# A change to a kernel

A Trainium2 kernel in raw Bass. Each change is traced through the code before it is run; then its result is given, and at the end why.

## The inputs

From the reference program:

~~~python
kernel_name = 'mk_seq_postln_d1_jaxref_r8_8f351b'
~~~

The reference program's inputs, by name, type and shape:

~~~text
L0_attn_x: float32 [8, 512, 128]
L0_attn_Wq: float32 [128, 1024]
L0_attn_Wk: float32 [128, 1024]
L0_attn_Wv: float32 [128, 1024]
L0_attn_Wo: float32 [1024, 128]
L0_attn_null_k: float32 [1, 16, 1, 64]
L0_attn_null_v: float32 [1, 16, 1, 64]
L0_attn_logit_scale: float32 [16]
L0_ffn_wg: float32 [32, 128]
L0_ffn_w1: float32 [32, 128, 128]
L0_ffn_w2: float32 [32, 128, 128]
L0_ffn_w3: float32 [32, 128, 128]
L0_ffn_sw1: float32 [128, 128]
L0_ffn_sw2: float32 [128, 128]
L0_ffn_sw3: float32 [128, 128]
~~~

## The kernel

This version passes the check below. Parts that the changes do not touch are left out, as marked.

~~~python
from contextlib import ExitStack
import concourse.bass as bass
from concourse import mybir
F32 = mybir.dt.float32
F16 = mybir.dt.float16
BF16 = mybir.dt.bfloat16
I32 = mybir.dt.int32
U32 = mybir.dt.uint32
ALU = mybir.AluOpType
ACT = mybir.ActivationFunctionType
AX = mybir.AxisListType.X
NB, T, C, H, D = 8, 512, 128, 16, 64
E, TOPK, NG = 32, 4, 8
N = NB * T
CAP = int(1.25 * N * TOPK / E)
NT = N // 128
ROW = 130
FAR = 1 << 20
EPS = 1e-5
NEG = -1e30
OFF = [0, 512, 1024, 896]
LEN = [512, 384, 256, 128]
SEGS = [(0, 512, [0]), (512, 512, [1, 3]), (1024, 256, [2])]
LM = 7
PBUF = 3
PSPLIT = 896
class Count:
    def __init__(self, sem):
        self.sem = sem
        self.n = 0
class Queue:
    def __init__(self):
        self.todo = []
        self.seen = {}
    def wait(self, *marks):
        for mark in marks:
            if mark is None:
                continue
            count, value = mark
            if self.seen.get(id(count), 0) < value:
                self.seen[id(count)] = value
                self.todo.append(lambda e, s=count.sem, v=value: e.wait_ge(s, v))
    def do(self, fn, count=None, by=1):
        if count is None:
            self.todo.append(fn)
            return None
        count.n += by
        self.todo.append(lambda e, s=count.sem: fn(e).then_inc(s, by))
        return (count, count.n)
    def dma(self, fn, count):
        return self.do(fn, count, 16)
    def emit(self, e):
        for fn in self.todo:
            fn(e)
def build(nc, x, Wq, Wk, Wv, Wo, null_k, null_v, logit_scale, wg, w1, w2, w3, sw1, sw2, sw3, out):
    ctx = ExitStack()
    with ctx:
        def sb(name, shape, dt):
            return ctx.enter_context(nc.sbuf_tensor(name, shape, dt))
        def count(name):
            return Count(ctx.enter_context(nc.semaphore(name)))
        xe = nc.dram_tensor("xe_rows", (E * CAP, ROW), F32, kind="Internal").ap()
        y4 = nc.dram_tensor("y_rows", (N * TOPK, C), F32, kind="Internal").ap()
        x1t_d = nc.dram_tensor("x1_t", (C, N), F32, kind="Internal").ap()
# ... lines 65 to 68 left out
        KH = sb("KH", [128, 2, 512], F16)
        KL = sb("KL", [128, 2, 512], F16)
        QH = sb("QH", [128, 2, 512], F16)
        QL = sb("QL", [128, 2, 512], F16)
        VH = sb("VH", [128, 2, 4, 4, 65], F16)
        VL = sb("VL", [128, 2, 4, 4, 64], F16)
        PF = sb("PF", [128, PBUF, 1280], F32)
        PH = sb("PH", [128, PBUF, 1280], F16)
        PL = sb("PL", [128, PBUF, 1280], F16)
        Y = sb("Y", [128, 2, 4, 256], F32)
        R = sb("R", [128, 2, 4, 16], F32)
        BIG = sb("BIG", [128, 2816], F32)
        YT = BIG[:, 0:1024].rearrange("p (a n) -> p a n", a=2)
        RT = sb("RT", [16, 512], F32)
        WQH = sb("WQH", [128, 1024], F16)
        WQL = sb("WQL", [128, 1024], F16)
        WKH = sb("WKH", [128, 1024], F16)
        WKL = sb("WKL", [128, 1024], F16)
        WVH = sb("WVH", [128, 1024], F16)
        WVL = sb("WVL", [128, 1024], F16)
        UH = sb("UH", [128, 16], F16)
        UL = sb("UL", [128, 16], F16)
        WO = sb("WO", [128, 8, 128], F32)
        NVO = sb("NVO", [16, 128], F32)
        WGT = sb("WGT", [128, 32], F32)
        SW = sb("SW", [128, 3, 128], F32)
        X = sb("X", [128, 4, 128], F32)
        XR = sb("XR", [128, 4, 128], F32)
        XH = sb("XH", [128, 2, 512], F16)
        XL = sb("XL", [128, 2, 512], F16)
        X1 = sb("X1", [128, NT, 128], F32)
        X1T = sb("X1T", [128, 512], F32)
        PAY = sb("PAY", [128, 4, 4, ROW], F32)
        M0 = sb("M0", [128, 512], F32)
        JUNK = sb("JUNK", [128, 2, 512], F16)
        IDF = sb("IDF", [128, 128], F32)
        ID16 = sb("ID16", [128, 128], F16)
        NID16 = sb("NID16", [128, 128], F16)
        LT = sb("LT", [128, 128], BF16)
        ONES = sb("ONES", [128, 128], BF16)
        NS = sb("NS", [128, 2, 4, 16], F32)
        MXV = sb("MXV", [128, 2, 4, 4], F32)
        MM = sb("MM", [128, 2, 4, 4], F32)
        NG16 = sb("NG16", [128, 2, 4, 4], F16)
        NMD = sb("NMD", [128, 2, 4, 4], F32)
        PN = sb("PN", [128, 3, 4, 4], F32)
        MROW = sb("MROW", [4, 512], F16)
        D4 = sb("D4", [128, 2, 4], F32)
        RD = sb("RD", [128, 2, 4], F32)
        XA = sb("XA", [128, 2, 4, 128], F32)
        ST6 = sb("ST6", [128, 4, 6], F32)
        MV = sb("MV", [128, 4, 2], F32)
        VE = sb("VE", [128, 4], F32)
        RS = sb("RS", [128, 4], F32)
        MHALF = sb("MHALF", [128, 4], F32)
        IO8 = sb("IO8", [128, 8, 4], F32)
        IO32 = sb("IO32", [128, 4, 32], F32)
        LG = sb("LG", [128, 4, 32], F32)
        LMX = sb("LMX", [128, 4], F32)
        EX = sb("EX", [128, 4, 32], F32)
        SM = sb("SM", [128, 4], F32)
        RSM = sb("RSM", [128, 4], F32)
        SC = sb("SC", [128, 4, 32], F32)
        GM = sb("GM", [128, 4, 8], F32)
        G8 = sb("G8", [128, 4, 8], F32)
        GI = sb("GI", [128, 4, 8], U32)
        GIF = sb("GIF", [128, 4, 4], F32)
        EQ = sb("EQ", [128, 4, 8, 4], F32)
        KEEP = sb("KEEP", [128, 4, 8], F32)
        KM1 = sb("KM1", [128, 4, 8], F32)
        MS1 = EX
        MS = sb("MS", [128, 4, 32], F32)
        V8 = sb("V8", [128, 4, 8], F32)
        I8 = sb("I8", [128, 4, 8], U32)
        IF = sb("IF", [128, 4, 4], F32)
        SW4 = sb("SW4", [128, 4], F32)
        SWE = sb("SWE", [128, 4], F32)
        RW = sb("RW", [128, 4], F32)
        OH = sb("OH", [128, 4, 4, 32], BF16)
        MASK = sb("MASK", [128, 4, 32], BF16)
        BASE = sb("BASE", [128, 2, 32], F32)
        POS = sb("POS", [128, 4, 32], F32)
        PO = sb("PO", [128, 4, 4, 32], F32)
        PK = sb("PK", [128, 4, 4], F32)
        OV = sb("OV", [128, 4, 4], F32)
        DF = sb("DF", [128, 4, 4], F32)
        DEST = sb("DEST", [128, 4, 4], I32)
        LS = sb("LS", [128, 3, 16], F32)
        SB2 = sb("SB2", [128, 2, 44], F32)
        PS = ctx.enter_context(nc.psum_tensor("PS", [128, 8, 512], F32))
        STG16 = BIG[0:16, 2560:2816]
        spare = BIG[:, 2048:2560]
        NKB, NVB = spare[:, 0:128], spare[:, 128:256]
        WGS = spare[0:32, 256:384]
        NKC = STG16[:, 0:256].rearrange("p (a b) -> p a b", a=2)
# ... lines 164 to 201 left out
        STG = X1[:, :, :].rearrange("p a b -> p (a b)")
# ... lines 203 to 224 left out
        def fill_rows(i):
            nonlocal filled
            sp.wait(fill)
            if i < E * CAP // 2048:
                filled = sp.dma(lambda e: e.dma_start(
                    xe[i * 2048:(i + 1) * 2048, :].rearrange("(p k) r -> p k r", p=128), pay_rows), c_fill)
            else:
                i -= E * CAP // 2048
                filled = sp.dma(lambda e: e.dma_start(
                    y4[i * 2048:(i + 1) * 2048, :].rearrange("(p k) r -> p k r", p=128), pay_rows[:, :, 0:128]), c_fill)
        MISC = PS[:, 7, :]
# ... lines 236 to 315 left out
        c_y = count("c_y")
# ... lines 317 to 323 left out
        mark = {}
        def get(key):
            return None if key[1] < 0 else mark[key]
        taken = False
        def pause(n):
            for _ in range(n):
                yield
        def take():
            nonlocal taken
            while taken:
                yield
            taken = True
        def release(*marks):
            nonlocal taken, misc_free
            taken = False
            misc_free = list(marks)
        def load_x(b):
            sp.wait(get(("xT_pe", b - 1)))
            x_ld[b] = sp.dma(lambda e: e.dma_start(X[:, :, :], x_b[b]), c_x)
# ... lines 343 to 374 left out
        def proj_qk(u, kind, pp):
            nonlocal pj_use
            b, g = divmod(u, 4)
            wh, wl, hi = (WKH, WKL, KH) if kind == "k" else (WQH, WQL, QH)
            cols = slice((2 * g + pp) * 128, (2 * g + pp + 1) * 128)
            k = pj_use % 2
            pj_use += 1
            pe.wait(*mark["xT", b], *weights[kind], *pj_free[k])
            for i, (ww, xx) in enumerate(((wh, XH), (wl, XH), (wh, XL))):
                a = pe.do(lambda e, ww=ww, xx=xx, i=i: e.matmul(PS[:, 5 + k, :], ww[:, cols], xx[:, b % 2, :],
                                                               start=(i == 0), stop=(i == 2)), c_pj)
            mark["pj"] = (k, a)
        def proj_qk_high(u, kind, pp):
            hi = KH if kind == "k" else QH
            k, a = mark["pj"]
            act.wait(a, get((kind + "dma", u - 1)))
            mark["hi"] = (k, act.do(lambda e: e.activation(hi[:, pp, :], PS[:, 5 + k, :], ACT.Copy), c_aj))
        def proj_qk_low(u, kind, pp):
            hi = KH if kind == "k" else QH
            k, h = mark["hi"]
            pe.wait(h)
            a = pe.do(lambda e: e.matmul(PS[:, 5 + k, :], NID16[:, :], hi[:, pp, :], start=False, stop=True,
                                         skip_group_check=True), c_pj)
            mark["lo"] = (k, h, a)
        def proj_qk_copy(u, kind, pp):
            hi, lo = (KH, KL) if kind == "k" else (QH, QL)
            k, h, a = mark["lo"]
            act.wait(a)
            l = act.do(lambda e: e.activation(lo[:, pp, :], PS[:, 5 + k, :], ACT.Copy), c_aj)
            pj_free[k] = (l,)
            if pp == 1:
                s = u % 4
                sp.wait(h, l, k2one, get(("st", 4 * (u - 4) + 3)))
                A, B = slice(0, 64), slice(64, 128)
                if kind == "k":
                    moves = ((K1, A, 0, KH, A), (K1, B, 0, KL, A), (K1, A, 1, KL, B), (K1, B, 1, KH, B),
                             (K2, A, 0, KH, A), (K2, B, 1, KH, B))
                    cc = c_k[s]
                else:
                    moves = ((Q1, A, 0, QH, A), (Q1, B, 0, QH, A), (Q1, A, 1, QH, B), (Q1, B, 1, QH, B),
                             (Q2, A, 0, QL, A), (Q2, B, 1, QL, B))
                    cc = c_q[s]
                for dst, dp, ab, src, sq in moves:
                    mark[kind + "dma", u] = sp.dma(lambda e, dst=dst, dp=dp, ab=ab, src=src, sq=sq: e.dma_start(
                        dst[dp, s, ab, :, :].rearrange("p a t -> p (a t)"),
                        src[sq, :, :].rearrange("p a t -> p (a t)")), cc)
        def proj_v(u, half):
# ... lines 422 to 427 left out
            for q in range(2):
                t = slice((2 * half + q) * 128, (2 * half + q + 1) * 128)
                for i, (xx, ww) in enumerate(((XH, WVH), (XH, WVL), (XL, WVH))):
                    a = pe.do(lambda e, q=q, t=t, xx=xx, ww=ww, i=i: e.matmul(
                        PS[:, 5 + k, q * 256:(q + 1) * 256], xx[:, b % 2, t], ww[:, cols],
                        start=(i == 0), stop=(i == 2)), c_pj)
            mark["vproj", u, half] = a
            vcopies.append((v_copy, (u, half, k, a)))
        def v_copy(u, half, k, a):
            src = PS[:, 5 + k, :].rearrange("p (q h d) -> p q h d", q=2, h=4)
            dst = VH[:, u % 2, 2 * half:2 * half + 2, :, 0:64]
            act.wait(a, get(("pv", 4 * (u - 2) + 3)))
            h = act.do(lambda e: e.activation(dst, src, ACT.Copy), c_aj)
            dve.wait(a, h)
            l = dve.do(lambda e: e.tensor_tensor(VL[:, u % 2, 2 * half:2 * half + 2, :, :], src, dst,
                                                 ALU.subtract), c_dj)
            mark["v", u, half] = (h, l)
            pj_free[k] = (h, l)
        mx_free = {0: None, 1: None}
        mx_use = 0
        ttrs = [None, None]
        def max_bank(n, part):
            nonlocal mx_use, ttrs
            u, j = divmod(n, 4)
            ab, pp = j % 2, j // 2
            s, bank = u % 4, 2 + mx_use % 2
            pe.wait(mx_free[mx_use % 2], mark["kdma", u], mark["qdma", u])
            tiles = ([(3, 0)], [(2, 0), (0, 384)], [(1, 0)])[part]
            for q, c0 in tiles:
                a = pe.do(lambda e, q=q, c0=c0: e.matmul(
                    PS[:, bank, c0:c0 + 128 * (q + 1)], Q1[:, s, ab, pp, q * 128:(q + 1) * 128],
                    K1[:, s, ab, pp, 0:128 * (q + 1)], start=True, stop=True), c_mx)
            dve.wait(a, consts, get(("mfin", u - 2)))
            for q, c0 in tiles:
                w = 128 * (q + 1)
                k = c_ttr.n % 2
                dve.wait(ttrs[0])
                t = dve.do(lambda e, q=q, c0=c0, w=w, k=k: e.tensor_tensor_reduce(
                    JUNK[:, k, 0:w], PS[:, bank, c0:c0 + w], M0[:, 512 - w:512], 1.0, -3e38,
                    ALU.add, ALU.max, MXV[:, u % 2, q, 2 * ab + pp:2 * ab + pp + 1]), c_ttr)
                ttrs = [ttrs[1], t]
            mx_free[mx_use % 2] = t
            mx_use += 1
            if part == 2:
                mark["max", n] = t
        def row_max(u):
            b, g = divmod(u, 4)
            s = u % 4
            ns = NS[:, b % 2, :, 4 * g:4 * g + 4].rearrange("p q (pp ab) -> p q ab pp", ab=2)
            four = lambda t: t[:, u % 2, :, :].rearrange("p q (ab pp) -> p q ab pp", ab=2)
            dve.wait(mark["max", 4 * u + 3], mark["ns", b])
            a = dve.do(lambda e: e.tensor_tensor(four(MM), four(MXV), ns, ALU.max), c_dr)
            mark["mfin", u] = a
            yield
            dve.wait(a, get(("mT", u - 2)))
            ng = dve.do(lambda e: e.tensor_scalar(NG16[:, u % 2, :, :], MM[:, u % 2, :, :], -1.0, None, ALU.mult), c_dr)
            yield
            dve.wait(ng, get(("pn", u - 2)))
            nm = dve.do(lambda e: e.tensor_tensor(four(NMD), four(NG16), ns, ALU.add), c_dr)
            yield
            yield from take()
            rows = MISC[0:4, 0:256].bitcast(F16)
            pe.wait(ng, *misc_free)
            for q in range(4):
                a = pe.do(lambda e, q=q: e.transpose(rows[:, q * 128:(q + 1) * 128], NG16[:, u % 2, q, :],
                                                     ID16[:, :]), c_pm)
            mark["mT", u] = a
            yield
            act.wait(a, get(("mdma", u - 1)))
            a = act.do(lambda e: e.activation(MROW[:, :], rows, ACT.Copy), c_am)
            release(a)
            sp.wait(a, k2one)
            for ab in range(2):
                for pp in range(2):
                    p = 64 * (1 - ab)
                    mark["mdma", u] = sp.dma(lambda e, ab=ab, pp=pp, p=p: e.dma_start(
                        Q2[p:p + 1, s, ab, pp, :], MROW[2 * ab + pp:2 * ab + pp + 1, :]), c_mrow)
            yield
            act.wait(nm, get(("y", 4 * (u - 3) + 3)))
            mark["pn", u] = act.do(lambda e: e.activation(PN[:, u % 3, :, :], NMD[:, u % 2, :, :], ACT.Exp), c_aj)
            yield
        st_free = {0: None, 1: None}
        st_use = 0
        def scores(n, seg):
            nonlocal st_use
            u, j = divmod(n, 4)
            ab, pp = j % 2, j // 2
            s, bank = u % 4, st_use % 2
            c0, w, keys = SEGS[seg]
            pe.wait(st_free[bank], mark["kdma", u], mark["qdma", u], mark["mdma", u])
            for i in keys:
                o = OFF[i] - c0
                for kk, qq, first in ((K1, Q1, True), (K2, Q2, False)):
                    a = pe.do(lambda e, i=i, o=o, kk=kk, qq=qq, first=first: e.matmul(
                        PS[:, bank, o:o + LEN[i]], kk[:, s, ab, pp, i * 128:(i + 1) * 128],
                        qq[:, s, ab, pp, i * 128:512], start=first, stop=not first), c_st)
            mark["st", n] = a
            act.wait(a, get(("hc", n - PBUF)), get(("lc", n - PBUF)), get(("lp", n - PBUF)))
            a = act.do(lambda e: e.activation(PF[:, n % PBUF, c0:c0 + w], PS[:, bank, 0:w], ACT.Exp), c_exp)
            st_free[bank] = a
            st_use += 1
            pool.wait(a)
            if seg == 1:
                d = PF[:, n % PBUF, 512:1280].rearrange("p (k c) -> p k c", k=2)[:, :, 0:128]
                mark["mask", n, 1] = pool.do(lambda e, d=d: e.affine_select(
                    out=d, in_=d, compare_op=ALU.is_ge, fill=0.0, base=0, pattern=[[0, 2], [1, 128]],
                    channel_multiplier=-1), c_mask)
            else:
                d = PF[:, n % PBUF, c0:c0 + 128]
                mark["mask", n, seg] = pool.do(lambda e, d=d: e.affine_select(
                    out=d, in_=d, compare_op=ALU.is_ge, fill=0.0, base=0, pattern=[[1, 128]],
                    channel_multiplier=-1), c_mask)
        def high_p(n):
            masks = [mark["mask", n, k] for k in range(3)]
            act.wait(*masks, get(("pv", n - PBUF)))
            mark["hc", n] = act.do(lambda e: e.activation(PH[:, n % PBUF, :], PF[:, n % PBUF, :], ACT.Copy), c_hc)
        def low_p(n):
            masks = [mark["mask", n, k] for k in range(3)]
            for eng, cc, c0, c1 in ((dve, c_lc, 0, PSPLIT), (pool, c_lp, PSPLIT, 1280)):
                eng.wait(*masks, mark["hc", n], get(("pv", n - PBUF)))
                a = eng.do(lambda e, c0=c0, c1=c1: e.tensor_tensor(
                    PL[:, n % PBUF, c0:c1], PF[:, n % PBUF, c0:c1], PH[:, n % PBUF, c0:c1], ALU.subtract), cc)
                mark["lc" if eng is dve else "lp", n] = a
        def values(n, qs):
            u, j = divmod(n, 4)
            ab, pp = j % 2, j // 2
            h = 2 * pp + ab
            bank = 4
            pe.wait(mark["hc", n], mark["lc", n], mark["lp", n], *mark["v", u, 0], *mark["v", u, 1], get(("y", n - 1)))
            for q in qs:
                for i in range(q + 1):
                    c0 = OFF[i] + 128 * (q - i)
                    p, vs = slice(c0, c0 + 128), u % 2
                    pe.do(lambda e, q=q, i=i, p=p, vs=vs: e.matmul(
                        PS[:, bank, q * 65:q * 65 + 65], PH[:, n % PBUF, p], VH[:, vs, i, h, :],
                        start=(i == 0), stop=False))
                    pe.do(lambda e, q=q, i=i, p=p, vs=vs: e.matmul(
                        PS[:, bank, q * 65:q * 65 + 64], PH[:, n % PBUF, p], VL[:, vs, i, h, :],
                        start=False, stop=False))
                    a = pe.do(lambda e, q=q, i=i, p=p, vs=vs: e.matmul(
                        PS[:, bank, q * 65:q * 65 + 65], PL[:, n % PBUF, p], VH[:, vs, i, h, :],
                        start=False, stop=(i == q)), c_pv)
            mark["pv", n] = a
        def take_y(n):
            u, j = divmod(n, 4)
            b, g = divmod(u, 4)
            ab, pp = j % 2, j // 2
            col, h = 2 * ab + pp, 2 * pp + ab
            acc = PS[:, 4, 0:260].rearrange("p (q d) -> p q d", q=4)
            pn = PN[:, u % 3, :, col]
            dve.wait(mark["pv", n], mark["pn", u], get(("rd", n - 2)))
            a = dve.do(lambda e: e.tensor_tensor(D4[:, n % 2, :], acc[:, :, 64], pn, ALU.add), c_y)
            yield
            dve.wait(a, get(("y", n - 2)))
            a = dve.do(lambda e: e.reciprocal(RD[:, n % 2, :], D4[:, n % 2, :]), c_y)
            mark["rd", n] = a
            yield
            dve.wait(a, get(("yT", u - 2)), get(("rT", b - 2)))
            mark["r", b] = dve.do(lambda e: e.tensor_tensor(R[:, b % 2, :, 4 * g + h], RD[:, n % 2, :], pn, ALU.mult), c_y)
            mark["y", n] = dve.do(lambda e: e.tensor_tensor(
                Y[:, u % 2, :, h * 64:(h + 1) * 64], acc[:, :, 0:64],
                RD[:, n % 2, :].unsqueeze(2).broadcast_to((128, 4, 64)), ALU.mult), c_y)
            yield
        def reload_x(b):
            sp.wait(get(("xa0", b - 1)))
            mark["xr", b] = sp.dma(lambda e: e.dma_start(XR[:, :, :], x_b[b]), c_xr)
        def unit_out(u):
            b, g = divmod(u, 4)
            s = b % 2
            for pp in range(2):
                yield from take()
                pe.wait(mark["y", 4 * u + 3], *misc_free)
                for q in range(4):
                    a = pe.do(lambda e, q=q, pp=pp: e.transpose(MISC[:, q * 128:(q + 1) * 128],
                                                         Y[:, u % 2, q, pp * 128:(pp + 1) * 128], IDF[:, :]), c_pm)
                mark["yT", u] = a
                yield
                act.wait(a, get(("wo", u - 1)))
                a = act.do(lambda e, pp=pp: e.activation(YT[:, pp, :], MISC, ACT.Copy), c_am)
                release(a)
                yield
            if g == 3:
                yield from take()
                pe.wait(mark["r", b], *misc_free)
                for q in range(4):
                    a = pe.do(lambda e, q=q: e.transpose(MISC[0:16, q * 128:(q + 1) * 128], R[:, s, q, :],
                                                         IDF[:, :]), c_pm)
                mark["rT", b] = a
                yield
                act.wait(a, get(("wo", u - 4)))
                a = act.do(lambda e: e.activation(RT[:, :], MISC[0:16, :], ACT.Copy), c_am)
                release(a)
                yield
            yield from take()
            pe.wait(nvo, l_wo, *misc_free)
            for q in range(4):
                o, t = MISC[:, q * 128:(q + 1) * 128], slice(q * 128, (q + 1) * 128)
                pe.do(lambda e, o=o, t=t: e.matmul(o, YT[:, 0, t], WO[:, 2 * g, :], start=True, stop=False))
                a = pe.do(lambda e, o=o, t=t: e.matmul(o, YT[:, 1, t], WO[:, 2 * g + 1, :],
                                                       start=False, stop=(g < 3)), c_pm)
                if g == 3:
                    a = pe.do(lambda e, o=o, t=t: e.matmul(o, RT[:, t], NVO[:, :], start=False, stop=True), c_pm)
                if q == 1:
                    yield
            mark["wo", u] = a
            yield
            dve.wait(a, mark["xr", b], get(("x1", b - 2)), get(("xa", u - 1)))
            a = dve.do(lambda e: e.tensor_tensor(
                XA[:, s, :, :].rearrange("p q c -> p (q c)"), MISC,
                (XR[:, :, :] if g == 0 else XA[:, s, :, :]).rearrange("p q c -> p (q c)"), ALU.add), c_dm)
            mark["xa", u] = a
            if g == 0:
                mark["xa0", b] = a
            release(a)
            yield
        def finish(b):
            s = b % 2
            def step(fn, *waits, cc=None):
                dve.wait(*waits)
                return dve.do(fn, cc or c_dv)
            while ("xa", 4 * b + 3) not in mark:
                yield
# ... lines 650 to 656 left out
            pool.wait(a, mark["xa", 4 * b + 3])
            a = pool.do(lambda e: e.tensor_scalar(VE[:, :], MV[:, :, 1], EPS, None, ALU.add), c_pg)
            pool.wait(a)
            rs = pool.do(lambda e: e.tensor_tensor(RS[:, :], VE[:, :], MHALF[:, :], ALU.pow), c_pg)
            yield from pause(6)
            for q in range(4):
                a = step(lambda e, q=q: e.tensor_scalar(
                    X1[:, 4 * b + q, :], XA[:, s, q, :], MV[:, q, 0:1], RS[:, q:q + 1], ALU.subtract, ALU.mult),
                    rs, *stage_free)
            mark["x1", b] = x1 = a
            yield from pause(3)
            yield from take()
            pe.wait(x1, *misc_free)
            for q in range(4):
                a = pe.do(lambda e, q=q: e.transpose(MISC[:, q * 128:(q + 1) * 128], X1[:, 4 * b + q, :],
                                                     IDF[:, :]), c_pm)
            mark["xT1", b] = a
            yield from pause(2)
            act.wait(a, get(("gate", b - 1)), get(("xts", b - 1)))
            a = act.do(lambda e: e.activation(X1T[:, :], MISC, ACT.Copy), c_am)
            release(a)
            sp.wait(a)
            mark["xts", b] = sp.dma(lambda e: e.dma_start(x1t_d[:, b * 512:(b + 1) * 512], X1T[:, :]), c_xts)
            yield from pause(2)
            yield from take()
            pe.wait(a, wgt, *misc_free)
            for q in range(4):
                g = pe.do(lambda e, q=q: e.matmul(MISC[:, q * 32:(q + 1) * 32], X1T[:, q * 128:(q + 1) * 128],
                                                  WGT[:, :], start=True, stop=True), c_pm)
            mark["gate", b] = g
            yield from pause(2)
            a = step(lambda e: e.tensor_copy(LG[:, :, :].rearrange("p q e -> p (q e)"), MISC[:, 0:128]),
                     g, get(("ex", b - 1)), cc=c_dm)
# ... lines 690 to 693 left out
            a = step(lambda e: e.tensor_tensor(LG[:, :, :], LG[:, :, :],
                                               LMX[:, :].unsqueeze(2).broadcast_to((128, 4, 32)), ALU.subtract), a)
            act.wait(a)
            ex = act.do(lambda e: e.activation(EX[:, :, :], LG[:, :, :], ACT.Exp), c_aj)
            mark["ex", b] = ex
            yield
            a = step(lambda e: e.tensor_reduce(SM[:, :], EX[:, :, :], AX, ALU.add), ex)
            yield
            a = step(lambda e: e.reciprocal(RSM[:, :], SM[:, :]), a)
            yield
            a = step(lambda e: e.tensor_tensor(SC[:, :, :], EX[:, :, :],
                                               RSM[:, :].unsqueeze(2).broadcast_to((128, 4, 32)), ALU.mult), a)
            yield
            a = step(lambda e: e.tensor_reduce(
# ... lines 708 to 710 left out
            for q in range(4):
                a = step(lambda e, q=q: e.max(G8[:, q, :], GM[:, q, :]), a if q == 0 else None)
            yield
            for q in range(4):
                a = step(lambda e, q=q: e.max_index(GI[:, q, :], G8[:, q, :], GM[:, q, :]), a if q == 0 else None)
            yield
            a = step(lambda e: e.tensor_copy(GIF[:, :, :], GI[:, :, 0:4]), a)
            yield
            for q in range(4):
                a = step(lambda e, q=q: e.tensor_tensor(
                    EQ[:, q, :, :], IO8[:, :, :], GIF[:, q, :].unsqueeze(1).broadcast_to((128, 8, 4)),
                    ALU.is_equal), a if q == 0 else None)
            yield
            a = step(lambda e: e.tensor_reduce(KEEP[:, :, :].rearrange("p q g -> p (q g)"),
                                               EQ[:, :, :, :].rearrange("p q g k -> p (q g) k"), AX, ALU.add), a)
            yield
            g4 = lambda t: t[:, :, :].rearrange("p q (g i) -> p (q g) i", i=4)
            b4 = lambda t: t[:, :, :].rearrange("p q g -> p (q g)").unsqueeze(2).broadcast_to((128, 32, 4))
            step(lambda e: e.tensor_scalar(KM1[:, :, :], KEEP[:, :, :], -1.0, None, ALU.add), a)
            a = step(lambda e: e.tensor_tensor(g4(MS1), g4(SC), b4(KEEP), ALU.mult))
            yield
            a = step(lambda e: e.tensor_tensor(g4(MS), g4(MS1), b4(KM1), ALU.add), a)
            yield
            for q in range(4):
                a = step(lambda e, q=q: e.max(V8[:, q, :], MS[:, q, :]), a if q == 0 else None)
            yield
            v8 = a
# ... lines 738 to 755 left out
            def mask_of(e, q):
                with nc.allow_low_precision(reason="sums of four zeros and ones, at most 1"):
                    return e.tensor_reduce(MASK[:, q, :], OH[:, q, :, :].rearrange("p k e -> p e k"), AX, ALU.add)
# ... lines 759 to 765 left out
            for q in range(4):
                for r in range(q + 1):
                    a = pe.do(lambda e, q=q, r=r: e.matmul(
                        MISC[:, q * 32:(q + 1) * 32], LT[:, :] if r == q else ONES[:, :], MASK[:, r, :],
                        start=(r == 0), stop=(r == q)), c_pm)
            for r in range(4):
                a = pe.do(lambda e, r=r: e.matmul(MISC[:, 128:160], ONES[:, :], MASK[:, r, :],
                                                  start=(r == 0), stop=(r == 3)), c_pm)
            mark["pos", b] = a
            yield from pause(2)
            base = BASE[:, b % 2, :]
            p = step(lambda e: e.tensor_tensor(
                POS[:, :, :], MISC[:, 0:128].rearrange("p (q e) -> p q e", q=4),
                base.unsqueeze(1).broadcast_to((128, 4, 32)), ALU.add), a, mark.get("base"), cc=c_dm)
            a = step(lambda e: e.tensor_tensor(BASE[:, (b + 1) % 2, :], MISC[:, 128:160], base, ALU.add), cc=c_dm)
            mark["base"] = a
            release(a)
            yield
            for q in range(4):
                a = step(lambda e, q=q: e.tensor_tensor(
                    PO[:, q, :, :], OH[:, q, :, :], POS[:, q, :].unsqueeze(1).broadcast_to((128, 4, 32)),
                    ALU.mult), p if q == 0 else None)
                if q % 2:
                    yield
            a = step(lambda e: e.tensor_reduce(PK[:, :, :].rearrange("p q k -> p (q k)"),
                                               PO[:, :, :, :].rearrange("p q k e -> p (q k) e"), AX, ALU.add), a)
            yield
            step(lambda e: e.tensor_scalar(DF[:, :, :], IF[:, :, :], float(CAP), None, ALU.mult), a)
            a = step(lambda e: e.tensor_scalar(OV[:, :, :], PK[:, :, :], float(CAP), float(FAR), ALU.is_ge, ALU.mult))
            yield
            a = step(lambda e: e.tensor_tensor(DF[:, :, :], DF[:, :, :], PK[:, :, :], ALU.add), a)
            yield
            a = step(lambda e: e.tensor_tensor(DF[:, :, :], DF[:, :, :], OV[:, :, :], ALU.add), a)
            yield
            while left or ready:
                scatter()
            mark["dest", b] = step(lambda e: e.tensor_copy(DEST[:, :, :], DF[:, :, :]), a, get(("scat", b - 1)), filled)
            mark["payw", b] = step(lambda e: e.tensor_tensor(
                PAY[:, :, :, 129], V8[:, :, 0:4], RW[:, :].unsqueeze(2).broadcast_to((128, 4, 4)), ALU.mult), w)
            yield
            act.wait(get(("scat", b - 1)), filled, x1)
            pool.wait(get(("scat", b - 1)), filled)
            for q in range(4):
                t = 4 * b + q
                mark["payx", b, q] = act.do(lambda e, q=q, t=t: e.activation(
                    PAY[:, q, :, 0:128], X1[:, t, :].unsqueeze(1).broadcast_to((128, 4, 128)), ACT.Copy), c_aj)
                mark["payi", b, q] = pool.do(lambda e, q=q, t=t: e.iota(
                    PAY[:, q, :, 128:129].bitcast(I32), pattern=[[1, 4], [0, 1]], base=t * 512,
# ... lines 814 to 819 left out
        def scatter():
            if not left and ready:
                b = ready.pop(0)
                left.extend((b, q, k) for q in range(4) for k in range(4))
            if not left:
                return
            b, q, k = left.pop(0)
            pool.wait(mark["dest", b], mark["payw", b], mark["payx", b, q], mark["payi", b, q], filled)
            mark["scat", b] = pool.dma(lambda e: e.indirect_dma_start(
                out=xe[:, :], out_offset=bass.IndirectOffsetOnAxis(ap=DEST[:, q, k:k + 1], axis=0),
                in_=PAY[:, q, k, :], in_offset=None, bounds_check=E * CAP - 1, oob_is_err=False), c_sc)
            mark["scats", b] = mark.get(("scats", b), 0) + 1
        c_xts = count("c_xts")
        todo = {}
        def at(ms, fn, *args):
            todo.setdefault(ms, []).append((fn, args))
        for b in range(NB):
            o = 16 * b
# ... lines 838 to 852 left out
        NH = 16 * NB
        slow, quick, ys, outq = [], [], [], []
        def tick(gens):
            while gens:
                try:
                    next(gens[0])
                    return True
                except StopIteration:
                    gens.pop(0)
            return False
        def drain(gens):
            while gens:
                for g in (quick, outq, slow):
                    tick(g)
        for ms in range(-17, NH + 3):
            mine = todo.pop(ms, [])
            live, mlive = 0 <= ms < NH, 0 <= ms + LM < NH
            vlive, plive = 0 <= ms - 2 < NH, 0 <= ms - 1 < NH
            pick = lambda *fns: [t for t in mine if t[0] in fns]
            def run(jobs):
                for fn, args in jobs:
                    fn(*args)
            qk, vv = pick(proj_qk), pick(proj_v)
            vc, vcopies = vcopies, []
            run(pick(load_x, reload_x, fill_rows))
            if (ms + LM - 4) % 4 == 0 and 0 <= (ms + LM - 4) // 4 < 4 * NB:
                drain(quick)
                quick.append(row_max((ms + LM - 4) // 4))
            for fn, args in pick(x_transpose, null_scores):
                quick.append(fn(*args))
            if 0 <= ms - 3 < NH:
                ys.append(take_y(ms - 3))
            if live:
                scores(ms, 0)
            tick(ys)
            if mlive:
                max_bank(ms + LM, 0)
            run(vc)
            if plive:
                high_p(ms - 1)
            run(qk)
            tick(ys)
            tick(quick)
            if live:
                scores(ms, 1)
            for fn, args in qk:
                proj_qk_high(*args)
            while tick(ys):
                pass
            if mlive:
                max_bank(ms + LM, 1)
            tick(outq)
            if plive:
                low_p(ms - 1)
            tick(quick)
            tick(slow)
            if live:
                scores(ms, 2)
            tick(slow)
            if vlive:
                values(ms - 2, (0, 1))
            tick(outq)
            tick(quick)
            for fn, args in qk:
                proj_qk_low(*args)
            if mlive:
                max_bank(ms + LM, 2)
            tick(slow)
            if vlive:
                values(ms - 2, (2,))
            tick(outq)
            tick(quick)
            run(vv)
            for fn, args in qk:
                proj_qk_copy(*args)
            if vlive:
                values(ms - 2, (3,))
            tick(slow)
            if ms - 3 >= 0 and (ms - 3) % 4 == 3:
                u = (ms - 3) // 4
                outq.append(unit_out(u))
                if u % 4 == 3:
                    slow.append(finish(u // 4))
            scatter()
            if ms % 2:
                scatter()
        drain(outq)
        drain(slow)
        while left or ready:
            scatter()
        assert not todo
        ph1 = K1[:, :, :, :, :].rearrange("p a b c d -> p (a b c d)").bitcast(F32)
        X1TA = K2[:, :, :, :, :].rearrange("p a b c d -> p (a b c d)").bitcast(F32)
        HZ = Q1[:, :, :, :, :].rearrange("p a b c d -> p (a b c d)").bitcast(F32)
        ph2 = Q2[:, :, :, :, :].rearrange("p a b c d -> p (a b c d)").bitcast(F32)
        EW = ph1[:, 0:1536].rearrange("p (s w n) -> p s w n", s=4, w=3)
        HS = ph1[:, 1536:2816].rearrange("p (s n) -> p s n", s=2)
        OUT = BIG[:, 0:2560].rearrange("p (s k n) -> p s k n", s=4, k=5)
        XE = ph2[:, 0:3900].rearrange("p (s k r) -> p s k r", s=6, k=5)
        XET = PF[:, 0:2, 0:640]
        SIL = Y[:, :, :, :].rearrange("p s a b -> p s (a b)")
# ... lines 954 to 958 left out
        def load_w(e_):
            s = e_ % 4
            sp.wait(get(("o_pe", e_ - 4)), *att_done)
            for i, w in enumerate((w1, w3, w2)):
                ew_ld[e_] = sp.dma(lambda e, i=i, w=w: e.dma_start(EW[:, s, i, :], w[e_]), c_w[s])
# ... lines 964 to 976 left out
        for ch in range(8):
            t = slice(ch * 512, (ch + 1) * 512)
            b1, b3 = ch % 2, 2 + ch % 2
            pe.wait(l_xa, l_sw, *att_done, st_free[0], st_free[1], mx_free[0], mx_free[1], *pj_free[0],
                    *pj_free[1], zt.get(ch - 2))
            pe.do(lambda e, t=t, b1=b1: e.matmul(PS[:, b1, :], SW[:, 0, :], X1TA[:, t], start=True, stop=True), c_ph)
            a = pe.do(lambda e, t=t, b3=b3: e.matmul(PS[:, b3, :], SW[:, 1, :], X1TA[:, t], start=True, stop=True), c_ph)
            act.wait(a, zt.get(ch - 2))
            s = act.do(lambda e, ch=ch, b1=b1: e.activation(SIL[:, ch % 2, 0:512], PS[:, b1, :], ACT.Silu), c_as)
            dve.wait(a, s)
            zt[ch] = dve.do(lambda e, ch=ch, t=t, b3=b3: e.tensor_tensor(HZ[:, t], PS[:, b3, :], SIL[:, ch % 2, 0:512],
                                                                         ALU.mult), c_dh)
        c_pz = count("c_pz")
        c_dz = count("c_dz")
        z = {}
        for b in range(NB):
            bank = 4 + b % 2
            pe.wait(zt[7], z.get(b - 2))
            for q in range(4):
                t = 4 * b + q
                a = pe.do(lambda e, q=q, t=t, bank=bank: e.matmul(
                    PS[:, bank, q * 128:(q + 1) * 128], HZ[:, t * 128:(t + 1) * 128], SW[:, 2, :],
                    start=True, stop=True), c_pz)
            dve.wait(a, *(mark["payx", b, q] for q in range(4)), mark["xT1", b])
            x1b = X1[:, 4 * b:4 * b + 4, :].rearrange("p q c -> p (q c)")
            z[b] = dve.do(lambda e, bank=bank, x1b=x1b: e.tensor_tensor(x1b, PS[:, bank, :], x1b, ALU.add), c_dz)
        xe_e = xe.rearrange("(e p k) r -> e p k r", e=E, k=5)
        m2 = {}
        g2 = m2.get
        def load_rows(e_):
            s = e_ % 6
            sp.wait(mark["scat", NB - 1], g2(("scat", e_ - 6)), g2(("tr", e_ - 6)), g2(("out", e_ - 6)))
            m2["xe", e_] = sp.dma(lambda e: e.dma_start(XE[:, s, :, :], xe_e[e_]), c_xe[s])
        def turn(e_):
            s = e_ % 6
            pe.wait(m2["xe", e_], g2(("xet", e_ - 1)), zt[7], z[6], z[7], *misc_free)
            for k in range(5):
                o = PS[:, 0, k * 128:(k + 1) * 128] if k < 3 else PS[:, 1, (k - 3) * 128:(k - 2) * 128]
                a = pe.do(lambda e, k=k, o=o: e.transpose(o, XE[:, s, k, 0:128], IDF[:, :]), c_pt)
            m2["tr", e_] = a
            dve.wait(a, g2(("h", e_ - 2)))
            dve.do(lambda e: e.tensor_copy(XET[:, e_ % 2, 0:384], PS[:, 0, 0:384]), c_dt)
            m2["xet", e_] = dve.do(lambda e: e.tensor_copy(XET[:, e_ % 2, 384:640], PS[:, 1, 0:256]), c_dt)
        def hidden(e_):
            s = e_ % 4
            pe.wait(ew_ld[e_], m2["xet", e_], g2(("sil", e_ - 1)), g2(("hs", e_ - 1)))
            for w, bank in ((0, 2), (1, 4)):
                for hf in range(2):
                    a = pe.do(lambda e, w=w, bank=bank, hf=hf: e.matmul(
                        PS[:, bank + hf, 0:320], EW[:, s, w, :], XET[:, e_ % 2, hf * 320:(hf + 1) * 320],
                        start=True, stop=True), c_ph)
            m2["h", e_] = a
            sil = SIL[:, e_ % 2, 0:640].rearrange("p (a n) -> p a n", a=2)
            act.wait(a, g2(("hs", e_ - 2)))
            m2["sil", e_] = act.do(lambda e: e.activation(sil, PS[:, 2:4, 0:320], ACT.Silu), c_as)
            dve.wait(a, m2["sil", e_], g2(("o_pe", e_ - 2)))
            m2["hs", e_] = dve.do(lambda e: e.tensor_tensor(
                HS[:, e_ % 2, :].rearrange("p (a n) -> p a n", a=2), PS[:, 4:6, 0:320], sil, ALU.mult), c_dh)
        def outs(e_):
            s = e_ % 4
            pe.wait(m2["hs", e_], g2(("out", e_ - 1)))
            for k in range(5):
                o = PS[:, 6, k * 128:(k + 1) * 128] if k < 3 else PS[:, 7, (k - 3) * 128:(k - 2) * 128]
                a = pe.do(lambda e, k=k, o=o: e.matmul(o, HS[:, e_ % 2, k * 128:(k + 1) * 128], EW[:, s, 2, :],
                                                       start=True, stop=True), c_po)
# ... lines 1042 to 1076 left out
        BUF = [X1TA[:, 0:2048], X1TA[:, 2048:4096], ph2[:, 0:2048], ph2[:, 2048:4096]]
        ACC = PF[:, :, 0:1024].rearrange("p s (a n) -> p s a n", a=2)
# ... lines 1079 to 1082 left out
        def load_y(b):
            sp.wait(*(m2["scat", E - 1 - i] for i in range(4)), m2["out", E - 1], zt[7], g3(("add", b - 4)))
            m3["ld", b] = sp.dma(lambda e: e.dma_start(
                BUF[b % 4].rearrange("p (q f) -> p q f", q=4), y4_b[b]), c_y4[b % 4])
# ... lines 1087 to 1089 left out
        OT = flat32(PH, 1024).rearrange("p (s q c) -> p s q c", s=2, q=4)
        PR = flat32(PL, 1024).rearrange("p (s q c) -> p s q c", s=2, q=4)
        def stats(k2):
            sbx = SB2[:, k2, :]
            return (sbx[:, 0:24].rearrange("p (q s) -> p q s", q=4), sbx[:, 24:32].rearrange("p (q s) -> p q s", q=4),
                    sbx[:, 32:36], sbx[:, 36:40], sbx[:, 40:44])
        def add_up(b):
# ... lines 1097 to 1100 left out
            st, mv, ve, rs, nb_ = stats(k2)
            pool.wait(m3["ld", b], g3(("add", b - 2)), m2["hs", E - 1])
            pair = pool.do(lambda e: e.tensor_tensor(PR[:, k2, :, :], yk[:, :, 2, :], yk[:, :, 3, :], ALU.add), c_pf)
            dve.wait(m3["ld", b], g3(("x2", b - 2)), m2["h", E - 1])
# ... lines 1105 to 1144 left out
        def _(e):
            pe.emit(e)
        @block.scalar
        def _(e):
            act.emit(e)
        @block.vector
        def _(e):
            dve.emit(e)
        @block.gpsimd
        def _(e):
            pool.emit(e)
        @block.sync
        def _(e):
            sp.emit(e)
_INS = ['L0_attn_x', 'L0_attn_Wq', 'L0_attn_Wk', 'L0_attn_Wv', 'L0_attn_Wo', 'L0_attn_null_k', 'L0_attn_null_v',
        'L0_attn_logit_scale', 'L0_ffn_wg', 'L0_ffn_w1', 'L0_ffn_w2', 'L0_ffn_w3', 'L0_ffn_sw1', 'L0_ffn_sw2',
        'L0_ffn_sw3']
def kernel(**inputs):
# ... lines 1163 to 1168 left out
    for name in _INS:
        a = _np.ascontiguousarray(inputs[name])
        arrays[f"in_{name}_dram"] = a
        args.append(nc.dram_tensor(f"in_{name}_dram", a.shape, _mybir.dt.from_np(a.dtype), kind="ExternalInput").ap())
    args.append(nc.dram_tensor("out_0_dram", (8, 512, 128), _mybir.dt.float32, kind="ExternalOutput").ap())
# ... lines 1174 to 1177 left out
~~~

## The check

Each version is built for the chip and then run in the instruction-level simulator with its race detector on. The run must end, and the outputs must be finite and agree with the reference within bounds. A version can fail by a data race, a semaphore race, a deadlock, NaN or inf, wrong values, a read of memory that it has not written, or a refusal by the build. The simulator fills memory that was never written with NaN and refuses most reads of bytes that still belong to an earlier tile.

## Change 1, to the kernel above

~~~diff
--- before.py
+++ after.py
@@ -484,7 +484,7 @@
             yield
             dve.wait(ng, get(("pn", u - 2)))
             nm = dve.do(lambda e: e.tensor_tensor(four(NMD), four(NG16), ns, ALU.add), c_dr)
-            yield
+            yield from pause(2)
             yield from take()
             rows = MISC[0:4, 0:256].bitcast(F16)
             pe.wait(ng, *misc_free)
@@ -552,20 +552,21 @@
             u, j = divmod(n, 4)
             ab, pp = j % 2, j // 2
             h = 2 * pp + ab
-            bank = 4
-            pe.wait(mark["hc", n], mark["lc", n], mark["lp", n], *mark["v", u, 0], *mark["v", u, 1], get(("y", n - 1)))
+            pe.wait(mark["hc", n], mark["lc", n], mark["lp", n], *mark["v", u, 0], *mark["v", u, 1],
+                    get(("y", n - 1)))
             for q in qs:
+                o = q * 65
                 for i in range(q + 1):
                     c0 = OFF[i] + 128 * (q - i)
                     p, vs = slice(c0, c0 + 128), u % 2
-                    pe.do(lambda e, q=q, i=i, p=p, vs=vs: e.matmul(
-                        PS[:, bank, q * 65:q * 65 + 65], PH[:, n % PBUF, p], VH[:, vs, i, h, :],
+                    pe.do(lambda e, o=o, i=i, p=p, vs=vs: e.matmul(
+                        PS[:, 4, o:o + 65], PH[:, n % PBUF, p], VH[:, vs, i, h, :],
                         start=(i == 0), stop=False))
-                    pe.do(lambda e, q=q, i=i, p=p, vs=vs: e.matmul(
-                        PS[:, bank, q * 65:q * 65 + 64], PH[:, n % PBUF, p], VL[:, vs, i, h, :],
+                    pe.do(lambda e, o=o, i=i, p=p, vs=vs: e.matmul(
+                        PS[:, 4, o:o + 64], PH[:, n % PBUF, p], VL[:, vs, i, h, :],
                         start=False, stop=False))
-                    a = pe.do(lambda e, q=q, i=i, p=p, vs=vs: e.matmul(
-                        PS[:, bank, q * 65:q * 65 + 65], PL[:, n % PBUF, p], VH[:, vs, i, h, :],
+                    a = pe.do(lambda e, q=q, o=o, i=i, p=p, vs=vs: e.matmul(
+                        PS[:, 4, o:o + 65], PL[:, n % PBUF, p], VH[:, vs, i, h, :],
                         start=False, stop=(i == q)), c_pv)
             mark["pv", n] = a
         def take_y(n):
@@ -583,10 +584,10 @@
             mark["rd", n] = a
             yield
             dve.wait(a, get(("yT", u - 2)), get(("rT", b - 2)))
-            mark["r", b] = dve.do(lambda e: e.tensor_tensor(R[:, b % 2, :, 4 * g + h], RD[:, n % 2, :], pn, ALU.mult), c_y)
             mark["y", n] = dve.do(lambda e: e.tensor_tensor(
                 Y[:, u % 2, :, h * 64:(h + 1) * 64], acc[:, :, 0:64],
                 RD[:, n % 2, :].unsqueeze(2).broadcast_to((128, 4, 64)), ALU.mult), c_y)
+            mark["r", b] = dve.do(lambda e: e.tensor_tensor(R[:, b % 2, :, 4 * g + h], RD[:, n % 2, :], pn, ALU.mult), c_y)
             yield
         def reload_x(b):
             sp.wait(get(("xa0", b - 1)))
@@ -605,7 +606,7 @@
                 act.wait(a, get(("wo", u - 1)))
                 a = act.do(lambda e, pp=pp: e.activation(YT[:, pp, :], MISC, ACT.Copy), c_am)
                 release(a)
-                yield
+                yield from pause(2)
             if g == 3:
                 yield from take()
                 pe.wait(mark["r", b], *misc_free)
@@ -617,7 +618,7 @@
                 act.wait(a, get(("wo", u - 4)))
                 a = act.do(lambda e: e.activation(RT[:, :], MISC[0:16, :], ACT.Copy), c_am)
                 release(a)
-                yield
+                yield from pause(2)
             yield from take()
             pe.wait(nvo, l_wo, *misc_free)
             for q in range(4):
@@ -884,23 +885,23 @@
                 ys.append(take_y(ms - 3))
             if live:
                 scores(ms, 0)
-            tick(ys)
             if mlive:
                 max_bank(ms + LM, 0)
+            tick(ys)
             run(vc)
             if plive:
                 high_p(ms - 1)
             run(qk)
-            tick(ys)
             tick(quick)
             if live:
                 scores(ms, 1)
+            tick(ys)
             for fn, args in qk:
                 proj_qk_high(*args)
+            if mlive:
+                max_bank(ms + LM, 1)
             while tick(ys):
                 pass
-            if mlive:
-                max_bank(ms + LM, 1)
             tick(outq)
             if plive:
                 low_p(ms - 1)
@@ -909,20 +910,18 @@
             if live:
                 scores(ms, 2)
             tick(slow)
-            if vlive:
-                values(ms - 2, (0, 1))
+            run(vv)
             tick(outq)
             tick(quick)
+            if mlive:
+                max_bank(ms + LM, 2)
             for fn, args in qk:
                 proj_qk_low(*args)
-            if mlive:
-                max_bank(ms + LM, 2)
             tick(slow)
             if vlive:
-                values(ms - 2, (2,))
+                values(ms - 2, (0, 1, 2))
             tick(outq)
             tick(quick)
-            run(vv)
             for fn, args in qk:
                 proj_qk_copy(*args)
             if vlive:
~~~

### Trace

1. Hunks in order.
 - `row_max`: one yield after `nm` becomes `pause(2)`. It touches when MISC (bank 7), MROW and `mark["mdma", u]` are emitted.
 - `values`: `bank` becomes the literal 4 and `q * 65` becomes `o`. It touches PS bank 4.
 - `take_y`: `mark["y", n]` is now issued before `mark["r", b]`, both on `c_y`. It touches Y, R, RD and PN.
 - `unit_out`: `pause(2)` after the YT and RT releases.
 - Main loop, first part: the `ys` ticks and `max_bank(.., 1)` change places. They touch banks 2, 3 and 4.
 - Main loop, second part: `run(vv)` moves before `proj_qk_low`, `max_bank(.., 2)` moves before it too, and `values` runs as (0, 1, 2) then (3,). They touch banks 2 to 6.

2. Values rewrite. The first two lambdas bind `o, i, p, vs`. The third also binds `q`, used by `stop=(i == q)`. `u`, `h` and `n` are locals of one call. For q=3, `o` is 195, the range is 195:260, and the VL form is 195:259. The reader is `PS[:, 4, 0:260]`. Each group in bank 4 is finished before the next group's `start=True`, so clearing the bank's bits interrupts no open sum. The numbers are the old ones.

3. Could the new order create a cycle of waits? `Queue.wait` takes a mark already returned by `do`, so every wait names an increment emitted earlier in the Python order. That order is itself a legal execution of all five queues. Example: DVE now has the part 1 reductions before Y of n-1, and PE waits for `("y", n - 1)` in `values(ms-2)`. The part 1 matmuls precede that wait on PE, so Y is reached. What can break is a mark looked up before it exists, or a wait that covers less than it did.

4. Swap in `take_y`. Say D4 has `c_y` value v. RD is v+1, Y is now v+2 and R is v+3. Formerly R was v+2 and Y v+3, so any wait on `("y", ..)` also covered the R multiply's reads of RD and `pn`. Each consumer needs a check.

5. RD overwrite. `dve.wait(a, get(("y", n - 2)))` precedes the reciprocal into `RD[:, n % 2]`, and R of n-2 reads that slot. Is R of n-2 still in flight? The same wait includes `a`, D4 of n, on the same semaphore. Four increments per n give: R(n-2) = 4(n-2)+4 = 4n-4, D4(n) = 4n+1. Reaching 4n+1 needs every earlier increment, R(n-2) included. Closed by `a`.

6. PN overwrite. ACT writes `PN[:, u % 3]` after `act.wait(nm, get(("y", 4 * (u - 3) + 3)))`. For u=3 this is y(3), value 15, while R(3), which still reads PN slot 0, is value 16. The direct wait no longer covers that read.

7. Does `nm` cover it? R(3) is emitted at ms=6. At ms=7 DVE runs `take_y(4)`, whose `dve.wait(a, ...)` waits for `c_y` at 17, so R(3) is seen complete by DVE. `row_max(3)` is appended at ms 4*3-3 = 9, so its `nm` follows that wait on DVE, and ACT waits for `nm`. The chain is R(3), c_y 17, nm, ACT. In general R(4u-9) is at ms 4u-6, the covering wait at 4u-5 and `nm` at 4u-3 or later. The last, u=31, has R(115) at ms 118, the wait at 119 and `nm` at 121. The read is ordered without relying on issue order.

8. Other users of the two marks. `values` waits `y(n-1)` before rewriting bank 4; only D4 and Y read that bank, with values 4(n-1)+1 and +3, both covered, and the R multiply touches no PSUM. The Y transposes wait for `mark["y", 4 * u + 3]`. The R transposes wait for `mark["r", b]`, and the while loop over `ys` finishes before `unit_out` is appended, so for b=0 it is R(15), value 64. The waits on `yT` and `rT` stand before both multiplies.

9. Is `mark["mdma", u]` there for `scores(4u, 0)`? `row_max(u)` starts at ms 4u-3 with an empty `quick`, and each ms still holds four `tick(quick)` calls, 12 in total. The steps are: tick 1 MM, 2 NG16, 3 NMD, 4 pause, 5 transposes, 6 MROW and DMAs. Six are spare. MISC can be held by `finish` across `pause(2)`, or by `unit_out` across up to two or three of its own ticks. The added pauses in `unit_out` lie after `release`, so they lengthen no hold. Slow and outq ticks are interleaved with quick ones, so a hold costs a few ticks. The mark arrives in time.

10. `unit_out` length. There are three `tick(outq)` calls per ms, 12 per unit. A g<3 unit grows from about 7 to 9 steps, and g=3 from about 9 to 12. `take_y(4u)` looks up `yT(u-2)` at ms 4u+3, and that unit was appended at 4u-2, five ms before. Its second transpose set, whose mark must replace the first, comes at about the fourth tick, so it is in time even with a small backlog. `finish` polls for `("xa", 4b+3)`. `reload_x(b)` looks up `xa0(b-1)`, emitted about a ms later than before, near 16b-6; the line that schedules `reload_x` is left out, so only the spacing can be judged.

11. `run(vv)` earlier. `proj_qk` takes bank 5+k and a following `proj_v` the other, since `pj_use` alternates. The V matmuls therefore do not clear bits in the bank that `proj_qk_low` accumulates on with `start=False`. The Trainium skill's PSUM page confines that clearing to the bank holding the output. The `c_pj` values are handed out in PE order, so V's smaller values before the low pass's larger one are consistent. `v_copy` still runs in the next ms, before `run(qk)`. The waits of `proj_v` are partly left out; its ms is unchanged, and xT would be needed by the K projection earlier still.

12. Max banks. `2 + mx_use % 2` is still used in part order 0, 1, 2, each behind `mx_free`. JUNK stays behind `ttrs[0]`. The moved part 2 still precedes the next ms, where `row_max` looks up `("max", 4u+3)`. The scores banks 0 and 1 keep their order and waits. `pv` is overwritten by the (3,) call before `take_y` in the next ms.

13. Weighing. The riskiest access is the ACT write of PN against the late R multiply, whose direct wait fell one short; it is closed by `take_y`'s next `dve.wait(a, ...)` together with `nm`. RD is closed by the same semaphore. The residual risk is a mark missing through the left-out schedule, which would stop the build. The forecast is that the version passes.

Verdict before the run: it passes the check (chance of passing: 88 in 100).

### Result

The version passed the check.

## Why change 1 passed

A near version failed with a data race:

~~~text
PsumBankConflict: PSUM bank conflict (core 0): DVE READ(PS) and the earlier PE WRITE(PS) both use PSUM bank 4, partitions 0-31, and nothing orders them: the earlier instruction is PE instruction #260 and engine DVE is only synchronized with PE instructions through #239.
Prior Instruction I-413 :  PE Matmult out=[dt.float32@PS_set+2373:[[4096, 128], [1, 65]]] in=[dt.float16@VH_set+325:[[2080, 128], [1, 65]], dt.float16@PH_set+1792:[[3840, 128], [1, 128]]] start_tensor_calc=False stop_tensor_calc=False tile_size=(128, 128) tile_position=(0, 0) 
[cut]
~~~

From that version to this one (the hunks that bear on the fault; 5 others are left out):

~~~diff
--- before.py
+++ after.py
@@ -549,6 +549,4 @@
                     PL[:, n % PBUF, c0:c1], PF[:, n % PBUF, c0:c1], PH[:, n % PBUF, c0:c1], ALU.subtract), cc)
                 mark["lc" if eng is dve else "lp", n] = a
-        def pv_place(n, q):
-            return q if n % 2 == 0 or q == 3 else 4 + q
         def values(n, qs):
             u, j = divmod(n, 4)
@@ -556,7 +554,7 @@
             h = 2 * pp + ab
             pe.wait(mark["hc", n], mark["lc", n], mark["lp", n], *mark["v", u, 0], *mark["v", u, 1],
-                    get(("y", n - 1 if 3 in qs else n - 2)))
+                    get(("y", n - 1)))
             for q in qs:
-                o = pv_place(n, q) * 65
+                o = q * 65
                 for i in range(q + 1):
                     c0 = OFF[i] + 128 * (q - i)
~~~

The place most easily broken is PSUM bank 4, which `values` writes on PE and `take_y` reads on DVE. This version keeps `get(("y", n - 1))` in every `pe.wait` of `values`. PE therefore cannot write head n until DVE has finished D4 and Y of n-1. DVE's wait on `mark["pv", n]` orders the other direction.

The near version waited for `n - 1 if 3 in qs else n - 2` and put odd heads at `4 + q`, so that early parts could overlap the previous reads in other columns. Its message names a PE write at 2373. That is 2048 + 325, bank 4 column 5·65, with PH offset 1280 + 512 and VH offset 325: n = 1, q = 1, i = 1. The conflicting DVE read is likely `take_y(0)`, which is synchronized with PE only through #239, before #260. Disjoint columns do not help. The message rejects unordered accesses to one bank, and the Trainium skill's PSUM page states that two engines on one bank and quadrant collide even at disjoint columns.

The Y/R swap also holds. `c_y` reaches 17 in `take_y(4)` before the `nm` that releases PN slot 0.

On a chip. No chip run of this version is shown, and a pass in the simulator leaves that open.

The trace in hindsight. Step 8 decided it: `values` waits for `y(n-1)`, and D4 and Y are the only reads of head n-1's sums in bank 4, at 4(n-1)+1 and 4(n-1)+3. Steps 5 to 7 recount correctly (15, 16, 17; 118, 119, 121).

Step 10's "about a ms later than before, near 16b-6" rests on holds on MISC. With no hold on MISC, the seventh tick before and the ninth now both fall in the third ms after 16b-10, so 16b-7 in both.

Step 11 rested on left-out lines of `proj_v`, and step 10 on the left-out scheduling of `reload_x`. The pass settles that no mark was missing and that the moved V projection raised no conflict in the simulator.

To carry over. When a change to waits or placement lets one engine write PSUM while another drains it, check the order for the whole bank and quadrant, since separate columns do not separate the accesses. When two increments on one semaphore swap places, recount every wait that covered the later one.
